# A change to a kernel

A Trainium2 kernel in raw Bass. Each change is traced through the code before it is run; then its result is given, and at the end why.

## The inputs

From the reference program:

~~~python
kernel_name = 'mk_decoder_postln_d1_seqx_r4_8f1ff5'
~~~

The reference program's inputs, by name, type and shape:

~~~text
x: float32 [32, 256, 256]
ctx_1024: float32 [32, 256, 256]
mask_BxS2_bk1: bool [32, 256]
L0_attn_ln1_w: float32 [4, 256]
L0_attn_conv_w: float32 [4, 256, 4]
L0_attn_conv_b: float32 [4, 256]
L0_attn_wi: float32 [4, 4, 64, 64]
L0_attn_wf: float32 [4, 4, 64, 64]
L0_attn_wz: float32 [4, 4, 64, 64]
L0_attn_wo: float32 [4, 4, 64, 64]
L0_attn_rker: float32 [4, 4, 64, 4, 64]
L0_attn_cell_b: float32 [4, 4, 4, 64]
L0_attn_gn_w: float32 [4, 256]
L0_attn_ln2_w: float32 [4, 256]
L0_attn_ff_up: float32 [4, 256, 672]
L0_attn_ff_down: float32 [4, 336, 256]
L0_attn_post_w: float32 [256]
L0_xattn_Wq: float32 [256, 1024]
L0_xattn_Wkv: float32 [256, 2048]
L0_xattn_Wo: float32 [1024, 256]
L0_xattn_bo: float32 [256]
L0_ffn_w_gate: float32 [1024, 256]
L0_ffn_w_up: float32 [1024, 256]
L0_ffn_w_down: float32 [256, 1024]
~~~

## The kernel

This version passes the check below. Parts that the changes do not touch are left out, as marked.

~~~python
from contextlib import ExitStack
import concourse.bass as bass
from concourse import mybir
F32 = mybir.dt.float32
F16 = mybir.dt.float16
BF16 = mybir.dt.bfloat16
U8 = mybir.dt.uint8
U32 = mybir.dt.uint32
ACT = mybir.ActivationFunctionType
ALU = mybir.AluOpType
AX_X = mybir.AxisListType.X
P = 128
B, S, D = 32, 256, 256
LAYERS, HEADS, DH, TAPS, UP = 4, 4, 64, 4, 336
HALF = D // P
GATES = 4
T = 8
CHUNKS = S // T
TOK = T * B
W = HALF * TOK
TURNS = CHUNKS + 2 * LAYERS
HIST = (TAPS - 1) * B
XFIRST = 2 * LAYERS + 1
XSLOTS = TURNS + XFIRST + 1
SPAN = (TURNS + 1) * T
FIRST = XFIRST * T
UT = 112
UTILES = UP // UT
FF_SCALE = 64.0
D_MIN = -40.0
GW = LAYERS * HALF * B
EPS = 1e-5
NEVER = -1e30
AHEADS, ADH = 16, 64
INNER = AHEADS * ADH
APAIRS = AHEADS // 2
FF = 1024
KT = S // P
CLIP = 5.0
SCALE = ADH ** -0.5
ROUND = 1.5 * 2.0 ** 23
ENGINES, DMA = 4, 16
LOG_EXP = "natural_log_exp_and_others"
def build(nc, a, out):
    x1 = nc.dram_tensor("x1_scratch", [P, HALF, B, SPAN], F32, kind="Internal").ap()
# ... lines 46 to 49 left out
def slstm(nc, ctx, a, x1):
    def sb(name, shape, dt=F32):
        return ctx.enter_context(nc.sbuf_tensor(name, shape, dt))
    def sem(name):
        return ctx.enter_context(nc.semaphore(name))
    bank = ctx.enter_context(nc.psum_tensor("banks", [P, 8, 512], F32))
# ... lines 56 to 109 left out
    const_step = sem("constants_step")
# ... lines 111 to 144 left out
    LAST = LAYERS
    PARTS, CELL_OPS, GROW_OPS, OUT_OPS, RESETS = 5, 6, 2, 13, 4
    CONV_OPS, CONV_POOL = HALF * TAPS, 2 * TAPS
    EVACS = 2 * HALF
    HEAD_VAR = (2, 3, 4, 6)
    MEAN2, VAR2 = (2, 3, 4, 6), (2, 3, 6, 7)
    MEAN1, VAR1 = (7, 6, 3, 7), (7, 6, 3, 7)
    LAST_MEAN, LAST_VAR, OUT_MEAN, OUT_VAR = 5, 5, 3, 7
    def half(buf, l, h):
        return buf[:, l, h * TOK:(h + 1) * TOK]
    def halves(buf, l):
        return buf[:, l, :].rearrange("p (h n) -> p h n", h=HALF)
# ... lines 157 to 168 left out
    loads = [(ln1, a["ln1"]), (ln2, a["ln2"]), (gn, a["gn_w"]), (conv_w, a["conv_w"]), (conv_b, a["conv_b"]),
             (cell_b, a["cell_b"])]
    rk_tmp = cen
    UPS, DOWNS = HALF * 2 * UP, UTILES * D
# ... lines 173 to 398 left out
            def silu(l):
                if l == 2:
                    act.wait_ge(conv2_step, CONV_OPS)
                if l == 3:
                    act.wait_ge(conv3_step, CONV_POOL)
                nc.scalar.activation(xs[:, l, :], xs[:, l, :], ACT.Silu).then_inc(xs_ready, 1)
# ... lines 405 to 440 left out
            def rstds(items, banks, at, n, e, var_ready, log_done, done):
                for l in items:
                    act.wait_ge(var_ready, l + 1)
                    log_var(l, banks[l], at, n, e, log_done)
                for l in items:
                    act.wait_ge(log_done, l + 1)
                    exp_half(l, at, n, done)
# ... lines 448 to 645 left out
            def residual(l):
                if l == 0:
                    dve.wait_ge(x_copied, DMA)
                dve.wait_ge(down_ready, fed(l))
                nc.vector.scalar_tensor_tensor(out=xr[:, l + 1, :], in0=bank[:, up_bank(l), :], scalar=1 / FF_SCALE,
                                               in1=xm[:, l, :], op0=ALU.mult, op1=ALU.add).then_inc(xr_ready, 1)
# ... lines 652 to 887 left out
def attend_and_feed(nc, ctx, a, x1, out):
    def sb(name, shape, dt=F32):
        return ctx.enter_context(nc.sbuf_tensor(name, shape, dt))
    def sem(name):
        return ctx.enter_context(nc.semaphore(name))
    PER = 2
    PASSES = B // PER
    QT = S // P
    NS = APAIRS * KT
    RING = 4
    SCORES, UNITS, OUTB, FFB = 3, 5, 5, 6
    ROUNDS = 4
    bank = ctx.enter_context(nc.psum_tensor("banks2", [P, 8, 512], F32))
    wq = sb("wq", [P, HALF, INNER])
    wkv = sb("wkv", [P, HALF, 2 * INNER])
    wo = sb("wo", [P, APAIRS, D])
    bo = sb("bo", [P, D])
    ff_raw = sb("ff_raw", [P, 3, HALF * FF])
# ... lines 906 to 913 left out
    mask_u8 = mask_words[:].bitcast(U8).rearrange("p (k b) -> p k b", k=KT)
    top = sb("score_top", [P, KT, B])
    onesf = sb("ones_f32", [P, P])
    identf = sb("identity_f32", [P, P])
    onesb = sb("ones_bf16", [P, P], BF16)
    identb = sb("identity_bf16", [P, P], BF16)
    eps = sb("eps2", [P, 1])
    xb = sb("x1_features", [P, PER, HALF, S])
    cb = sb("context_features", [P, PER, HALF, S])
    qz = sb("q_by_head", [P, APAIRS, 2, S])
    kt_ = sb("k_features", [P, APAIRS, S])
    v = sb("v_tokens", [P, KT, INNER])
    pr = sb("scores", [P, RING, 2 * S])
    den = sb("denominator_log", [P, 2, S])
    ot = sb("attended", [P, APAIRS, S])
    xa = sb("x_plus_attended", [P, QT, D])
    x2 = sb("x2", [P, QT, D])
# ... lines 931 to 936 left out
    xqf = sb("x_rounded", [P, QT, D])
    xq = sb("x_quant", [P, QT, D], BF16)
    xqt = sb("x_quant_features", [P, QT, HALF, P], BF16)
    gate = sb("gate", [P, QT, FF])
    hf = sb("hidden_f32", [P, QT, FF])
# ... lines 942 to 945 left out
    w_loaded, const_step, consts, ones_ready, ident_ready = (sem("w2_loaded"), sem("const2_step"), sem("const2_ready"),
                                                            sem("ones2_ready"), sem("ident2_ready"))
    ff_sums, ff_ready, ff_op = sem("ff_sums_ready"), sem("ff_ready"), sem("ff_op")
    first_loaded, pass_go, pass_begun = sem("first_batches_loaded"), sem("pass_go"), sem("pass_begun")
    pass_sems = []
    def psem(name):
        pass_sems.append(sem(name))
        return pass_sems[-1]
    in_loaded, out_stored, pass_done = psem("batch_loaded"), psem("result_stored"), psem("pass_done")
    q_ready, q_evac = psem("q_ready"), psem("q_evac")
    k_ready, k_evac = psem("k_ready"), psem("k_evac")
    v_ready, v_evac = psem("v_ready"), psem("v_evac")
    s_ready, clip_done, exp_done = psem("s_ready"), psem("clip_done"), psem("exp_done")
    av_done, den_step, ot_done = psem("av_done"), psem("den_step"), psem("ot_done")
    att_ready, xa_done, mv_done, inputs_used = psem("att_ready"), psem("xa_done"), psem("mv_done"), psem("inputs_used")
    rstd_step, x2_done, quant_step = psem("rstd_step"), psem("x2_done"), psem("quant_step")
# ... lines 962 to 966 left out
    numbers = [s.num for s in pass_sems]
    pass_range = range(numbers[0], numbers[-1] + 1)
    assert numbers == list(pass_range)
    WLOADS = 8
    QUANT = 7
    with nc.Block() as block:
        @block.sync
        def _(sp):
            for dst, src in ((wq[:], a["wq"]), (wkv[:], a["wkv"]), (wo[:], a["wo"]), (bo[:], a["bo"].broadcast_to([P, D])),
                             (mask_words[:], a["mask"]), (ff_raw[:, 0], a["w_gate"]), (ff_raw[:, 1], a["w_up"]),
                             (ff_raw[:, 2], a["w_down"])):
                sp.dma_start(dst, src).then_inc(w_loaded, DMA)
            for j in range(PER):
                sp.dma_start(xb[:, j], x1[:, :, j, FIRST:FIRST + S]).then_inc(first_loaded, DMA)
                sp.dma_start(cb[:, j], a["ctx"][:, :, j]).then_inc(first_loaded, DMA)
            sp.wait_ge(first_loaded, 2 * PER * DMA)
            sp.sem_inc(pass_go, 1)
            def load_next(nxt, j):
                sp.wait_ge(inputs_used, j + 1)
                sp.dma_start(xb[:, j], x1[:, :, bass.ds(nxt, 1), FIRST:FIRST + S].rearrange(
                    "p h o s -> p h (o s)")).then_inc(in_loaded, DMA)
                sp.dma_start(cb[:, j], a["ctx"][:, :, bass.ds(nxt, 1)].rearrange("p h o s -> p h (o s)")).then_inc(in_loaded, DMA)
            def store(batch, j):
                for tt in range(QT):
                    sp.wait_ge(res_done, j * QT + tt + 1)
                    sp.dma_start(out[bass.ds(batch, 1), tt * P:(tt + 1) * P, :].rearrange("o t d -> t (o d)"),
                                 res[:, j, tt]).then_inc(out_stored, DMA)
            def end_pass(stores, loads):
                sp.wait_ge(out_stored, stores * QT * DMA)
                if loads:
                    sp.wait_ge(in_loaded, 2 * PER * DMA)
                sp.wait_ge(pass_done, 3)
                sp.sem_clear(pass_range)
                sp.sem_inc(pass_go, 1)
            load_next(PER, 0)
            load_next(PER + 1, 1)
            store(0, 1)
            end_pass(1, True)
            with sp.Fori(0, PASSES - 2) as k:
                load_next(k * PER + 2 * PER, 0)
                store(k * PER + (PER - 1), 0)
                load_next(k * PER + (2 * PER + 1), 1)
                store(k * PER + PER, 1)
                end_pass(PER, True)
            store(B - PER - 1, 0)
            store(B - PER, 1)
            end_pass(PER, False)
            store(B - 1, 0)
            sp.wait_ge(out_stored, QT * DMA)
        @block.gpsimd
        def _(pool):
            nc.gpsimd.memset(onesf[:], 1.0).then_inc(ones_ready, 1)
            nc.gpsimd.memset(onesb[:], 1.0).then_inc(ones_ready, 1)
            pool.wait_ge(ones_ready, 2)
            for i_, o_ in ((identf, onesf), (identb, onesb)):
                nc.gpsimd.affine_select(out=i_[:], in_=o_[:], compare_op=ALU.is_equal, fill=0.0, base=0,
                                        pattern=[[1, P]], channel_multiplier=-1).then_inc(ident_ready, 1)
        @block.tensor
        def _(pe):
            def unit(j, u):
                b = u % UNITS
                if u >= UNITS:
                    o = u - UNITS
                    if o < RING:
                        pe.wait_ge(q_evac, 2 * (RING * j + o + 1))
                    else:
                        pe.wait_ge(k_evac, RING * (j - 1) + o + 1)
                elif j > 0 and u < SCORES:
                    pe.wait_ge(clip_done, NS * j)
                elif j > 0:
                    pe.wait_ge(ot_done, APAIRS * j)
                n = u % RING
                if u < 2 * RING:
                    src, w_ = (xb, wq) if u < RING else (cb, wkv)
                    for i in range(2):
                        for h in range(HALF):
                            mm = nc.tensor.matmul(bank[:, b, i * S:(i + 1) * S], w_[:, h, (2 * n + i) * P:(2 * n + i + 1) * P],
                                                  src[:, j, h, :], start=h == 0, stop=h == HALF - 1)
                    mm.then_inc(q_ready if u < RING else k_ready, 1)
                else:
                    kt, c = n // 2, n % 2
                    for h in range(HALF):
                        mm = nc.tensor.matmul(bank[:, b, :], cb[:, j, h, kt * P:(kt + 1) * P],
                                              wkv[:, h, INNER + c * 512:INNER + (c + 1) * 512], start=h == 0, stop=h == HALF - 1)
                    mm.then_inc(v_ready, 1)
            def scores(j, i):
                pair, kt = i // KT, i % KT
                if i == 0:
                    pe.wait_ge(q_evac, 2 * RING * (j + 1))
                    pe.wait_ge(k_evac, RING * (j + 1))
                    pe.wait_ge(v_evac, RING * (j + 1))
                if i >= SCORES:
                    pe.wait_ge(clip_done, NS * j + i - SCORES + 1)
                nc.tensor.matmul(bank[:, i % SCORES, :], kt_[:, pair, kt * P:(kt + 1) * P],
                                 qz[:, pair].rearrange("p a s -> p (a s)"), start=True, stop=True).then_inc(s_ready, 1)
            def attend(j, pair):
                b = SCORES + pair % 2
                if pair >= 2:
                    pe.wait_ge(ot_done, APAIRS * j + pair - 1)
                for kt in range(KT):
                    i = pair * KT + kt
                    pe.wait_ge(exp_done, NS * j + i + 1)
                    for hh in range(2):
                        r = slice(ADH * hh, ADH * (hh + 1))
                        e = pr[:, i % RING, hh * S:(hh + 1) * S]
                        head = (2 * pair + hh) * ADH
                        nc.tensor.matmul(bank[r, b, 0:S], v[:, kt, head:head + ADH], e, start=kt == 0, stop=False,
                                         skip_group_check=True)
                    for hh in range(2):
                        r = slice(ADH * hh, ADH * (hh + 1))
                        e = pr[:, i % RING, hh * S:(hh + 1) * S]
                        mm = nc.tensor.matmul(bank[r, b, S:2 * S], onesf[:, 0:ADH], e, start=False, stop=kt == KT - 1,
                                              skip_group_check=True)
                mm.then_inc(av_done, 1)
            def out_region(tt):
                return bank[:, OUTB, tt * D:(tt + 1) * D]
# ... lines 1083 to 1106 left out
            def feed_in(j, r):
                tt, c = r // 2, r % 2
                if r == 0:
                    pe.wait_ge(xqt_done, QT * (j + 1))
                else:
                    pe.wait_ge(h_done, ROUNDS * j + r)
                for m in range(2):
                    w_ = ff_t[:, m, :].rearrange("p (h n) -> p h n", h=HALF)
                    for h in range(HALF):
                        mm = nc.tensor.matmul(bank[:, FFB + m, :], xqt[:, tt, h, :], w_[:, h, c * 512:(c + 1) * 512],
                                              start=h == 0, stop=h == HALF - 1)
                mm.then_inc(gu_ready, 1)
# ... lines 1119 to 1125 left out
            def feed_out(j):
                for tt in range(QT):
# ... lines 1128 to 1132 left out
                    mm.then_inc(down_ready, 1)
            pe.wait_ge(w_loaded, DMA * WLOADS)
            pe.wait_ge(ident_ready, 2)
            pe.wait_ge(ff_op, 3)
            nc.tensor.matmul(bank[:, 7, 0:3], onesf[:], ff_part[:], start=True, stop=True).then_inc(ff_sums, 1)
            pe.wait_ge(ff_ready, 1)
            pe.wait_ge(consts, 1)
            with pe.Fori(0, PASSES) as k:
                pe.wait_ge(pass_go, k + 1)
                pe.sem_inc(pass_begun, 1)
                for j in range(PER):
                    for u in range(5):
                        unit(j, u)
                    transpose_x(j)
                    unit(j, 5)
                    feed_in(j, 0)
                    unit(j, 6)
                    feed_in(j, 1)
                    unit(j, 7)
                    feed_in(j, 2)
                    unit(j, 8)
                    feed_in(j, 3)
                    for u in range(9, 12):
                        unit(j, u)
                    residual(j)
                    for i in range(SCORES):
                        scores(j, i)
# ... lines 1160 to 1180 left out
        def _(act):
            def exps(j, i):
                act.wait_ge(clip_done, NS * j + i + 1)
                nc.scalar.activation(pr[:, i % RING, :], pr[:, i % RING, :], ACT.Exp, scale=SCALE).then_inc(exp_done, 1)
            def rstds(j, var_done, step, src):
                for tt in range(QT):
                    act.wait_ge(var_done, 2 * QT * j + QT + tt + 1)
                    nc.scalar.activation(rstd[:, tt, :], mv[:, tt, 1:2], ACT.Ln, bias=eps[:]).then_inc(step, 1)
                for tt in range(QT):
                    act.wait_ge(step, 2 * QT * j + tt + 1)
                    nc.scalar.activation(rstd[:, tt, :], rstd[:, tt, :], ACT.Exp, scale=-0.5).then_inc(step, 1)
            def x_features(j):
                for tt in range(QT):
                    act.wait_ge(xqt_ready, QT * j + tt + 1)
                    nc.scalar.activation(xqt[:, tt].rearrange("p h n -> p (h n)"), bank[:, FFB + tt, :].bitcast(BF16)[:, 0:D],
                                         ACT.Copy).then_inc(xqt_done, 1)
            def silu(j, r):
                tt, c = r // 2, r % 2
                act.wait_ge(gu_ready, ROUNDS * j + r + 1)
                nc.scalar.activation(gate[:, tt, c * 512:(c + 1) * 512], bank[:, FFB, :], ACT.Silu,
                                     scale=deq[:, tt, 0:1]).then_inc(gate_done, 1)
            def h_features(j):
                for tt in range(QT):
                    act.wait_ge(hqt_ready, QT * j + tt + 1)
                    nc.scalar.activation(hqt[:, tt].rearrange("p c n -> p (c n)"), bank[:, FFB + tt, :].bitcast(BF16),
                                         ACT.Copy).then_inc(hqt_done, 1)
            def query(j, n):
                act.wait_ge(q_ready, RING * j + n + 1)
                for hh in range(2):
                    r = slice(ADH * hh, ADH * (hh + 1))
                    nc.scalar.activation(qz[r, 2 * n:2 * n + 2, hh, :], bank[r, n % UNITS, :].rearrange("p (i s) -> p i s", i=2),
                                         ACT.Copy).then_inc(q_evac, 1)
            def value(j, n):
                act.wait_ge(v_ready, RING * j + n + 1)
                nc.scalar.activation(v[:, n // 2, (n % 2) * 512:(n % 2 + 1) * 512], bank[:, (2 * RING + n) % UNITS, :],
                                     ACT.Copy).then_inc(v_evac, 1)
            act.wait_ge(consts, 1)
            with act.Fori(0, PASSES) as k:
                act.wait_ge(pass_go, k + 1)
                act.sem_inc(pass_begun, 1)
                nc.scalar.preload_act_table_set(LOG_EXP)
                for j in range(PER):
                    rstds(j, mv_done, rstd_step, mv)
                    nc.scalar.preload_act_table(ACT.Silu)
                    for n in range(RING):
                        query(j, n)
                    x_features(j)
                    for r in range(3):
                        silu(j, r)
                    value(j, 0)
                    silu(j, 3)
                    nc.scalar.preload_act_table_set(LOG_EXP)
                    for n in range(1, RING):
                        value(j, n)
                    for i in range(SCORES):
                        exps(j, i)
                    for pair in range(APAIRS):
                        act.wait_ge(av_done, APAIRS * j + pair + 1)
                        if pair >= 2:
                            act.wait_ge(ot_done, APAIRS * j + pair - 1)
                        nc.scalar.activation(den[:, pair % 2, :], bank[:, SCORES + pair % 2, S:2 * S], ACT.Ln).then_inc(den_step, 1)
                        act.wait_ge(den_step, 2 * (APAIRS * j + pair) + 1)
                        nc.scalar.activation(den[:, pair % 2, :], den[:, pair % 2, :], ACT.Exp, scale=-1.0).then_inc(den_step, 1)
                        for i in range(2 * pair + SCORES, min(2 * pair + SCORES + 2, NS)):
                            exps(j, i)
# ... lines 1246 to 1260 left out
        @block.vector
        def _(dve):
            def clip(j, i, k):
                kt = i % KT
                dve.wait_ge(s_ready, NS * j + i + 1)
                if i >= RING:
                    dve.wait_ge(av_done, APAIRS * j + (i - RING) // KT + 1)
                elif j > 0:
                    dve.wait_ge(av_done, APAIRS * j)
                t_ = top[:, kt, bass.ds(k * PER + j, 1)]
                nc.vector.tensor_scalar(pr[:, i % RING, :], bank[:, i % SCORES, :], t_, -CLIP / SCALE, ALU.min, ALU.max).then_inc(clip_done, 1)
            def mean_var(j, src, src_done, done):
                for tt in range(QT):
                    if src_done is not None:
                        dve.wait_ge(src_done, QT * j + tt + 1)
                    elif j > 0:
                        dve.wait_ge(xa_done, QT * (j - 1) + tt + 1)
                    nc.vector.bn_stats(stat[:, tt, :], src[:, tt, :]).then_inc(done, 1)
                for tt in range(QT):
                    dve.wait_ge(done, 2 * QT * j + tt + 1)
                    nc.vector.bn_aggr(mv[:, tt, :], stat[:, tt, :]).then_inc(done, 1)
            def normalise(j, dst, src, step, done):
                for tt in range(QT):
                    dve.wait_ge(step, 2 * QT * j + QT + tt + 1)
                    nc.vector.tensor_scalar(dst[:, tt, :], src[:, tt, :], mv[:, tt, 0:1], rstd[:, tt, 0:1], ALU.subtract,
                                            ALU.mult).then_inc(done, 1)
            def quantise(j, stages, src, rounded, dst, src_done, step, c0, c1):
                def after(n, tt):
                    dve.wait_ge(step, QUANT * QT * j + (n - 1) * QT + tt + 1)
                for n in stages:
                    for tt in range(QT):
                        if n == 1:
                            dve.wait_ge(src_done[0], src_done[1] * (QT * j + tt + 1))
                            op = nc.vector.tensor_reduce(amax[:, tt, :], src[:, tt, :], AX_X, ALU.max, apply_absolute_value=True)
                        elif n == 2:
                            after(1, tt)
                            op = nc.vector.tensor_scalar(amax[:, tt, :], amax[:, tt, :], 1e-5, None, ALU.max)
                        elif n == 3:
                            after(2, tt)
                            op = nc.vector.reciprocal(q127[:, tt, :], amax[:, tt, :])
                        elif n == 4:
                            after(3, tt)
                            op = nc.vector.tensor_scalar(q127[:, tt, :], q127[:, tt, :], 127.0, None, ALU.mult)
                        elif n == 5:
                            op = nc.vector.tensor_scalar(deq[:, tt, c0:c1], ff_step[:, c0:c1], amax[:, tt, 0:1], None, ALU.mult)
                        elif n == 6:
                            after(4, tt)
                            op = nc.vector.tensor_scalar(rounded[:, tt, :], src[:, tt, :], q127[:, tt, 0:1], ROUND, ALU.mult, ALU.add)
                        else:
                            after(6, tt)
                            op = nc.vector.tensor_scalar(dst[:, tt, :], rounded[:, tt, :], -ROUND, 127.0, ALU.add, ALU.min)
                        op.then_inc(step, 1)
            def quantise_x(j):
                quantise(j, range(1, QUANT + 1), x2, xqf, xq, (x2_done, 1), quant_step, 0, 2)
            def quantise_h(j, stages):
                quantise(j, stages, hf, gate, hq, (h_done, ROUNDS // QT), hquant_step, 2, 3)
            def key(j, n):
                dve.wait_ge(k_ready, RING * j + n + 1)
                nc.vector.tensor_copy(kt_[:, 2 * n:2 * n + 2, :].rearrange("p i s -> p (i s)"),
                                      bank[:, (RING + n) % UNITS, :]).then_inc(k_evac, 1)
            def gated(j, r):
                tt, c = r // 2, r % 2
                dve.wait_ge(gate_done, ROUNDS * j + r + 1)
                nc.vector.scalar_tensor_tensor(out=hf[:, tt, c * 512:(c + 1) * 512], in0=bank[:, FFB + 1, :], scalar=deq[:, tt, 1:2],
                                               in1=gate[:, tt, c * 512:(c + 1) * 512], op0=ALU.mult, op1=ALU.mult).then_inc(h_done, 1)
            def fed(j):
                for tt in range(QT):
                    dve.wait_ge(down_ready, QT * j + tt + 1)
                    nc.vector.scalar_tensor_tensor(out=z[:, tt, :], in0=bank[:, FFB + tt, 0:D], scalar=deq[:, tt, 2:3],
                                                   in1=x2[:, tt, :], op0=ALU.mult, op1=ALU.add).then_inc(z_done, 1)
                mean_var(j, z, z_done, zmv_done)
            nc.vector.memset(qz[:], 0.0).then_inc(const_step, 1)
            nc.vector.memset(eps[:], EPS).then_inc(const_step, 1)
            nc.vector.memset(xa[:], 0.0).then_inc(const_step, 1)
            dve.wait_ge(w_loaded, DMA * WLOADS)
            nc.vector.tensor_scalar(top[:], mask_u8, 2 * CLIP / SCALE, -CLIP / SCALE, ALU.mult, ALU.add).then_inc(const_step, 1)
            for m in range(3):
                nc.vector.tensor_reduce(ff_part[:, m:m + 1], ff_raw[:, m, :], AX_X, ALU.add, apply_absolute_value=True).then_inc(ff_op, 1)
            dve.wait_ge(ff_sums, 1)
            nc.vector.tensor_scalar(ff_mean[:], bank[:, 7, 0:3], 1.0 / (D * FF), 1e-5, ALU.mult, ALU.max).then_inc(ff_op, 1)
            dve.wait_ge(ff_op, 4)
            nc.vector.reciprocal(ff_scale[:], ff_mean[:]).then_inc(ff_op, 1)
            nc.vector.tensor_scalar(ff_step[:], ff_mean[:], 1.0 / 127.0, None, ALU.mult).then_inc(ff_op, 1)
            dve.wait_ge(ff_op, 6)
            for m in range(3):
                nc.vector.tensor_scalar(ff_above[:], ff_raw[:, m, :], ff_scale[:, m:m + 1], 0.5, ALU.mult, ALU.is_gt).then_inc(ff_op, 1)
                nc.vector.tensor_scalar(ff_below[:], ff_raw[:, m, :], ff_scale[:, m:m + 1], -0.5, ALU.mult, ALU.is_lt).then_inc(ff_op, 1)
                dve.wait_ge(ff_op, 8 + 3 * m)
                nc.vector.tensor_tensor(ff_t[:, m, :], ff_above[:], ff_below[:], ALU.subtract).then_inc(ff_op, 1)
                dve.wait_ge(ff_op, 9 + 3 * m)
            dve.wait_ge(const_step, 4)
            dve.sem_inc(ff_ready, 1)
            dve.sem_inc(consts, 2)
            with dve.Fori(0, PASSES) as k:
                dve.wait_ge(pass_go, k + 1)
                dve.sem_inc(pass_begun, 1)
                for j in range(PER):
                    mean_var(j, xa, None, mv_done)
                    normalise(j, x2, xa, rstd_step, x2_done)
                    quantise_x(j)
                    key(j, 0)
                    key(j, 1)
                    gated(j, 0)
                    key(j, 2)
                    gated(j, 1)
                    key(j, 3)
                    gated(j, 2)
                    gated(j, 3)
                    for i in range(SCORES):
                        clip(j, i, k)
                    for pair in range(APAIRS):
# ... lines 1372 to 1387 left out
                dve.sem_inc(pass_done, 1)
            dve.wait_ge(pass_go, PASSES + 1)
            dve.sem_inc(pass_begun, 1)
            mean_var(0, xa, None, mv_done)
            normalise(0, x2, xa, rstd_step, x2_done)
            quantise_x(0)
            for r in range(ROUNDS):
                gated(0, r)
            quantise_h(0, range(1, QUANT + 1))
            fed(0)
            normalise(0, res[:, 0], z, zrstd_step, res_done)
def kernel(**inputs):
# ... lines 1400 to 1433 left out
    aps = {n: nc.dram_tensor(f"in_{n}", v.shape, mybir.dt.from_np(v.dtype), kind="ExternalInput").ap() for n, v in arrays.items()}
    out = nc.dram_tensor("out", [B, S, D], F32, kind="ExternalOutput").ap()
# ... lines 1436 to 1439 left out
~~~

## The check

Each version is built for the chip and then run in the instruction-level simulator with its race detector on. The run must end, and the outputs must be finite and agree with the reference within bounds. A version can fail by a data race, a semaphore race, a deadlock, NaN or inf, wrong values, a read of memory that it has not written, or a refusal by the build. The simulator fills memory that was never written with NaN and refuses most reads of bytes that still belong to an earlier tile.

## Change 1, to the kernel above

~~~diff
--- before.py
+++ after.py
@@ -1,3 +1,4 @@
+import math
 from contextlib import ExitStack
 import concourse.bass as bass
 from concourse import mybir
@@ -895,11 +896,13 @@
     QT = S // P
     NS = APAIRS * KT
     RING = 4
-    SCORES, UNITS, OUTB, FFB = 3, 5, 5, 6
-    ROUNDS = 4
+    SCORES, UBANKS, OUTB, FFB = 3, 5, 5, 6
+    ROUNDS, UNITS = 4, 12
+    W_SCALE, P_SCALE = 16.0, 256.0
+    S_SCALE = SCALE / W_SCALE ** 2
     bank = ctx.enter_context(nc.psum_tensor("banks2", [P, 8, 512], F32))
-    wq = sb("wq", [P, HALF, INNER])
-    wkv = sb("wkv", [P, HALF, 2 * INNER])
+    w_hi = sb("qkv_weights_hi", [P, 3, HALF, INNER], F16)
+    w_lo = sb("qkv_weights_lo", [P, 3, HALF, INNER], F16)
     wo = sb("wo", [P, APAIRS, D])
     bo = sb("bo", [P, D])
     ff_raw = sb("ff_raw", [P, 3, HALF * FF])
@@ -917,13 +920,18 @@
     identf = sb("identity_f32", [P, P])
     onesb = sb("ones_bf16", [P, P], BF16)
     identb = sb("identity_bf16", [P, P], BF16)
+    ones16 = sb("ones_f16", [P, ADH], F16)
     eps = sb("eps2", [P, 1])
+    log_scale = sb("log_prob_scale", [P, 1])
     xb = sb("x1_features", [P, PER, HALF, S])
     cb = sb("context_features", [P, PER, HALF, S])
-    qz = sb("q_by_head", [P, APAIRS, 2, S])
-    kt_ = sb("k_features", [P, APAIRS, S])
-    v = sb("v_tokens", [P, KT, INNER])
+    xc_hi = sb("batch_inputs_hi", [P, PER, 2, HALF, S], F16)
+    xc_lo = sb("batch_inputs_lo", [P, PER, 2, HALF, S], F16)
+    q_hi, q_lo = sb("q_hi", [P, APAIRS, S], F16), sb("q_lo", [P, APAIRS, S], F16)
+    k_hi, k_lo = sb("k_hi", [P, APAIRS, S], F16), sb("k_lo", [P, APAIRS, S], F16)
+    v_hi, v_lo = sb("v_hi", [P, KT, INNER], F16), sb("v_lo", [P, KT, INNER], F16)
     pr = sb("scores", [P, RING, 2 * S])
+    p_hi, p_lo = sb("probs_hi", [P, RING, 2 * S], F16), sb("probs_lo", [P, RING, 2 * S], F16)
     den = sb("denominator_log", [P, 2, S])
     ot = sb("attended", [P, APAIRS, S])
     xa = sb("x_plus_attended", [P, QT, D])
@@ -947,14 +955,14 @@
                                                             sem("ones2_ready"), sem("ident2_ready"))
     ff_sums, ff_ready, ff_op = sem("ff_sums_ready"), sem("ff_ready"), sem("ff_op")
     first_loaded, pass_go, pass_begun = sem("first_batches_loaded"), sem("pass_go"), sem("pass_begun")
+    first_split, w_split = sem("first_batch_split"), sem("weights_split")
     pass_sems = []
     def psem(name):
         pass_sems.append(sem(name))
         return pass_sems[-1]
-    in_loaded, out_stored, pass_done = psem("batch_loaded"), psem("result_stored"), psem("pass_done")
-    q_ready, q_evac = psem("q_ready"), psem("q_evac")
-    k_ready, k_evac = psem("k_ready"), psem("k_evac")
-    v_ready, v_evac = psem("v_ready"), psem("v_evac")
+    in_loaded = [psem(f"batch_loaded{j}") for j in range(PER)]
+    out_stored, pass_done, in_split = psem("result_stored"), psem("pass_done"), psem("inputs_split")
+    unit_ready, hi_done, lo_done, p_lo_done = psem("unit_ready"), psem("unit_hi_done"), psem("unit_lo_done"), psem("p_lo_done")
     s_ready, clip_done, exp_done = psem("s_ready"), psem("clip_done"), psem("exp_done")
     av_done, den_step, ot_done = psem("av_done"), psem("den_step"), psem("ot_done")
     att_ready, xa_done, mv_done, inputs_used = psem("att_ready"), psem("xa_done"), psem("mv_done"), psem("inputs_used")
@@ -967,12 +975,20 @@
     numbers = [s.num for s in pass_sems]
     pass_range = range(numbers[0], numbers[-1] + 1)
     assert numbers == list(pass_range)
-    WLOADS = 8
+    WLOADS = 9
+    w_tmp = [b[:].rearrange("p a n -> p (a n)") for b in (gate, hf, pr)]
+    def unit_parts(u):
+        n = u % RING
+        if u < 2 * RING:
+            return [b[:, 2 * n:2 * n + 2, :].rearrange("p i s -> p (i s)") for b in ((q_hi, q_lo) if u < RING else (k_hi, k_lo))]
+        return [b[:, n // 2, (n % 2) * 512:(n % 2 + 1) * 512] for b in (v_hi, v_lo)]
     QUANT = 7
     with nc.Block() as block:
         @block.sync
         def _(sp):
-            for dst, src in ((wq[:], a["wq"]), (wkv[:], a["wkv"]), (wo[:], a["wo"]), (bo[:], a["bo"].broadcast_to([P, D])),
+            for dst, src in ((w_tmp[0].rearrange("p (h n) -> p h n", h=HALF), a["wq"]),
+                             (w_tmp[1].rearrange("p (h n) -> p h n", h=HALF), a["wkv"][:, :, 0:INNER]),
+                             (w_tmp[2].rearrange("p (h n) -> p h n", h=HALF), a["wkv"][:, :, INNER:]), (wo[:], a["wo"]), (bo[:], a["bo"].broadcast_to([P, D])),
                              (mask_words[:], a["mask"]), (ff_raw[:, 0], a["w_gate"]), (ff_raw[:, 1], a["w_up"]),
                              (ff_raw[:, 2], a["w_down"])):
                 sp.dma_start(dst, src).then_inc(w_loaded, DMA)
@@ -984,33 +1000,35 @@
             def load_next(nxt, j):
                 sp.wait_ge(inputs_used, j + 1)
                 sp.dma_start(xb[:, j], x1[:, :, bass.ds(nxt, 1), FIRST:FIRST + S].rearrange(
-                    "p h o s -> p h (o s)")).then_inc(in_loaded, DMA)
-                sp.dma_start(cb[:, j], a["ctx"][:, :, bass.ds(nxt, 1)].rearrange("p h o s -> p h (o s)")).then_inc(in_loaded, DMA)
+                    "p h o s -> p h (o s)")).then_inc(in_loaded[j], DMA)
+                sp.dma_start(cb[:, j], a["ctx"][:, :, bass.ds(nxt, 1)].rearrange("p h o s -> p h (o s)")).then_inc(in_loaded[j], DMA)
             def store(batch, j):
                 for tt in range(QT):
                     sp.wait_ge(res_done, j * QT + tt + 1)
                     sp.dma_start(out[bass.ds(batch, 1), tt * P:(tt + 1) * P, :].rearrange("o t d -> t (o d)"),
                                  res[:, j, tt]).then_inc(out_stored, DMA)
-            def end_pass(stores, loads):
+            def end_pass(stores):
                 sp.wait_ge(out_stored, stores * QT * DMA)
-                if loads:
-                    sp.wait_ge(in_loaded, 2 * PER * DMA)
-                sp.wait_ge(pass_done, 3)
+                for j in range(PER):
+                    sp.wait_ge(in_loaded[j], 2 * DMA)
+                sp.wait_ge(pass_done, ENGINES)
                 sp.sem_clear(pass_range)
                 sp.sem_inc(pass_go, 1)
             load_next(PER, 0)
             load_next(PER + 1, 1)
             store(0, 1)
-            end_pass(1, True)
+            end_pass(1)
             with sp.Fori(0, PASSES - 2) as k:
                 load_next(k * PER + 2 * PER, 0)
                 store(k * PER + (PER - 1), 0)
                 load_next(k * PER + (2 * PER + 1), 1)
                 store(k * PER + PER, 1)
-                end_pass(PER, True)
+                end_pass(PER)
+            load_next(B - PER, 0)
             store(B - PER - 1, 0)
+            load_next(B - 1, 1)
             store(B - PER, 1)
-            end_pass(PER, False)
+            end_pass(PER)
             store(B - 1, 0)
             sp.wait_ge(out_stored, QT * DMA)
         @block.gpsimd
@@ -1021,62 +1039,93 @@
             for i_, o_ in ((identf, onesf), (identb, onesb)):
                 nc.gpsimd.affine_select(out=i_[:], in_=o_[:], compare_op=ALU.is_equal, fill=0.0, base=0,
                                         pattern=[[1, P]], channel_multiplier=-1).then_inc(ident_ready, 1)
+            def split_inputs(j, step, n):
+                for m, src in enumerate((xb, cb)):
+                    nc.gpsimd.tensor_copy(xc_hi[:, j, m], src[:, j]).then_inc(step, 1)
+                    pool.wait_ge(step, n + 2 * m + 1)
+                    nc.gpsimd.tensor_tensor(xc_lo[:, j, m], src[:, j], xc_hi[:, j, m], ALU.subtract).then_inc(step, 1)
+            def probs_lo(j, i):
+                pool.wait_ge(exp_done, 2 * (NS * j + i + 1))
+                nc.gpsimd.tensor_tensor(p_lo[:, i % RING, :], pr[:, i % RING, :], p_hi[:, i % RING, :], ALU.subtract).then_inc(p_lo_done, 1)
+            pool.wait_ge(first_loaded, 2 * PER * DMA)
+            split_inputs(0, first_split, 0)
+            with pool.Fori(0, PASSES) as k:
+                pool.wait_ge(pass_go, k + 1)
+                pool.sem_inc(pass_begun, 1)
+                split_inputs(1, in_split, 0)
+                for i in range(NS):
+                    probs_lo(0, i)
+                pool.wait_ge(unit_ready, UNITS)
+                pool.wait_ge(in_loaded[0], 2 * DMA)
+                split_inputs(0, in_split, 4)
+                for i in range(NS):
+                    probs_lo(1, i)
+                pool.wait_ge(p_lo_done, PER * NS)
+                pool.wait_ge(in_split, 8)
+                pool.sem_inc(pass_done, 1)
         @block.tensor
         def _(pe):
             def unit(j, u):
-                b = u % UNITS
-                if u >= UNITS:
-                    o = u - UNITS
-                    if o < RING:
-                        pe.wait_ge(q_evac, 2 * (RING * j + o + 1))
-                    else:
-                        pe.wait_ge(k_evac, RING * (j - 1) + o + 1)
+                b = u % UBANKS
+                if u == 0 and j > 0:
+                    pe.wait_ge(in_split, 4)
+                if u >= UBANKS:
+                    pe.wait_ge(lo_done, UNITS * j + u - UBANKS + 1)
                 elif j > 0 and u < SCORES:
                     pe.wait_ge(clip_done, NS * j)
                 elif j > 0:
                     pe.wait_ge(ot_done, APAIRS * j)
-                n = u % RING
-                if u < 2 * RING:
-                    src, w_ = (xb, wq) if u < RING else (cb, wkv)
+                m, n = u // RING, u % RING
+                src = 0 if m == 0 else 1
+                parts = ((w_hi, xc_hi), (w_lo, xc_hi), (w_hi, xc_lo))
+                if m < 2:
                     for i in range(2):
-                        for h in range(HALF):
-                            mm = nc.tensor.matmul(bank[:, b, i * S:(i + 1) * S], w_[:, h, (2 * n + i) * P:(2 * n + i + 1) * P],
-                                                  src[:, j, h, :], start=h == 0, stop=h == HALF - 1)
-                    mm.then_inc(q_ready if u < RING else k_ready, 1)
+                        for part, (w_, x_) in enumerate(parts):
+                            for h in range(HALF):
+                                mm = nc.tensor.matmul(bank[:, b, i * S:(i + 1) * S],
+                                                      w_[:, m, h, (2 * n + i) * P:(2 * n + i + 1) * P], x_[:, j, src, h, :],
+                                                      start=part == 0 and h == 0, stop=part == 2 and h == HALF - 1)
                 else:
                     kt, c = n // 2, n % 2
-                    for h in range(HALF):
-                        mm = nc.tensor.matmul(bank[:, b, :], cb[:, j, h, kt * P:(kt + 1) * P],
-                                              wkv[:, h, INNER + c * 512:INNER + (c + 1) * 512], start=h == 0, stop=h == HALF - 1)
-                    mm.then_inc(v_ready, 1)
+                    for part, (w_, x_) in enumerate(parts):
+                        for h in range(HALF):
+                            mm = nc.tensor.matmul(bank[:, b, :], x_[:, j, src, h, kt * P:(kt + 1) * P],
+                                                  w_[:, m, h, c * 512:(c + 1) * 512], start=part == 0 and h == 0,
+                                                  stop=part == 2 and h == HALF - 1)
+                mm.then_inc(unit_ready, 1)
             def scores(j, i):
-                pair, kt = i // KT, i % KT
+                pair, hh = i // 2, i % 2
+                r = slice(ADH * hh, ADH * (hh + 1))
                 if i == 0:
-                    pe.wait_ge(q_evac, 2 * RING * (j + 1))
-                    pe.wait_ge(k_evac, RING * (j + 1))
-                    pe.wait_ge(v_evac, RING * (j + 1))
+                    pe.wait_ge(lo_done, UNITS * (j + 1))
                 if i >= SCORES:
                     pe.wait_ge(clip_done, NS * j + i - SCORES + 1)
-                nc.tensor.matmul(bank[:, i % SCORES, :], kt_[:, pair, kt * P:(kt + 1) * P],
-                                 qz[:, pair].rearrange("p a s -> p (a s)"), start=True, stop=True).then_inc(s_ready, 1)
+                for kt in range(KT):
+                    for part, (k_, q_) in enumerate(((k_hi, q_hi), (k_lo, q_hi), (k_hi, q_lo))):
+                        mm = nc.tensor.matmul(bank[:, i % SCORES, kt * S:(kt + 1) * S], k_[r, pair, kt * P:(kt + 1) * P],
+                                              q_[r, pair, :], start=part == 0, stop=part == 2)
+                mm.then_inc(s_ready, 1)
             def attend(j, pair):
                 b = SCORES + pair % 2
                 if pair >= 2:
                     pe.wait_ge(ot_done, APAIRS * j + pair - 1)
-                for kt in range(KT):
-                    i = pair * KT + kt
-                    pe.wait_ge(exp_done, NS * j + i + 1)
-                    for hh in range(2):
-                        r = slice(ADH * hh, ADH * (hh + 1))
-                        e = pr[:, i % RING, hh * S:(hh + 1) * S]
-                        head = (2 * pair + hh) * ADH
-                        nc.tensor.matmul(bank[r, b, 0:S], v[:, kt, head:head + ADH], e, start=kt == 0, stop=False,
-                                         skip_group_check=True)
-                    for hh in range(2):
-                        r = slice(ADH * hh, ADH * (hh + 1))
-                        e = pr[:, i % RING, hh * S:(hh + 1) * S]
-                        mm = nc.tensor.matmul(bank[r, b, S:2 * S], onesf[:, 0:ADH], e, start=False, stop=kt == KT - 1,
-                                              skip_group_check=True)
+                for low in range(2):
+                    if low:
+                        pe.wait_ge(p_lo_done, NS * j + 2 * pair + 2)
+                    else:
+                        pe.wait_ge(exp_done, 2 * (NS * j + 2 * pair + 1) + 1)
+                    p_ = p_lo if low else p_hi
+                    for kt in range(KT):
+                        for v_ in ((v_hi,) if low else (v_hi, v_lo)):
+                            for hh in range(2):
+                                head = 2 * pair + hh
+                                nc.tensor.matmul(bank[ADH * hh:ADH * (hh + 1), b, 0:S], v_[:, kt, head * ADH:(head + 1) * ADH],
+                                                 p_[:, head % RING, kt * S:(kt + 1) * S], start=low == 0 and kt == 0 and v_ is v_hi,
+                                                 stop=False, skip_group_check=True)
+                        for hh in range(2):
+                            mm = nc.tensor.matmul(bank[ADH * hh:ADH * (hh + 1), b, S:2 * S], ones16[:],
+                                                  p_[:, (2 * pair + hh) % RING, kt * S:(kt + 1) * S], start=False,
+                                                  stop=low == 1 and kt == KT - 1, skip_group_check=True)
                 mm.then_inc(av_done, 1)
             def out_region(tt):
                 return bank[:, OUTB, tt * D:(tt + 1) * D]
@@ -1137,23 +1186,24 @@
             nc.tensor.matmul(bank[:, 7, 0:3], onesf[:], ff_part[:], start=True, stop=True).then_inc(ff_sums, 1)
             pe.wait_ge(ff_ready, 1)
             pe.wait_ge(consts, 1)
+            pe.wait_ge(first_split, 4)
             with pe.Fori(0, PASSES) as k:
                 pe.wait_ge(pass_go, k + 1)
                 pe.sem_inc(pass_begun, 1)
                 for j in range(PER):
-                    for u in range(5):
+                    for u in range(6):
                         unit(j, u)
                     transpose_x(j)
-                    unit(j, 5)
+                    unit(j, 6)
                     feed_in(j, 0)
-                    unit(j, 6)
+                    unit(j, 7)
                     feed_in(j, 1)
-                    unit(j, 7)
+                    unit(j, 8)
                     feed_in(j, 2)
-                    unit(j, 8)
+                    unit(j, 9)
                     feed_in(j, 3)
-                    for u in range(9, 12):
-                        unit(j, u)
+                    unit(j, 10)
+                    unit(j, 11)
                     residual(j)
                     for i in range(SCORES):
                         scores(j, i)
@@ -1181,7 +1231,9 @@
         def _(act):
             def exps(j, i):
                 act.wait_ge(clip_done, NS * j + i + 1)
-                nc.scalar.activation(pr[:, i % RING, :], pr[:, i % RING, :], ACT.Exp, scale=SCALE).then_inc(exp_done, 1)
+                nc.scalar.activation(p_hi[:, i % RING, :], pr[:, i % RING, :], ACT.Exp, scale=S_SCALE, bias=log_scale[:]).then_inc(exp_done, 1)
+                act.wait_ge(exp_done, 2 * (NS * j + i) + 1)
+                nc.scalar.activation(pr[:, i % RING, :], pr[:, i % RING, :], ACT.Exp, scale=S_SCALE, bias=log_scale[:]).then_inc(exp_done, 1)
             def rstds(j, var_done, step, src):
                 for tt in range(QT):
                     act.wait_ge(var_done, 2 * QT * j + QT + tt + 1)
@@ -1204,16 +1256,11 @@
                     act.wait_ge(hqt_ready, QT * j + tt + 1)
                     nc.scalar.activation(hqt[:, tt].rearrange("p c n -> p (c n)"), bank[:, FFB + tt, :].bitcast(BF16),
                                          ACT.Copy).then_inc(hqt_done, 1)
-            def query(j, n):
-                act.wait_ge(q_ready, RING * j + n + 1)
-                for hh in range(2):
-                    r = slice(ADH * hh, ADH * (hh + 1))
-                    nc.scalar.activation(qz[r, 2 * n:2 * n + 2, hh, :], bank[r, n % UNITS, :].rearrange("p (i s) -> p i s", i=2),
-                                         ACT.Copy).then_inc(q_evac, 1)
-            def value(j, n):
-                act.wait_ge(v_ready, RING * j + n + 1)
-                nc.scalar.activation(v[:, n // 2, (n % 2) * 512:(n % 2 + 1) * 512], bank[:, (2 * RING + n) % UNITS, :],
-                                     ACT.Copy).then_inc(v_evac, 1)
+            def unit_hi(j, u):
+                act.wait_ge(unit_ready, UNITS * j + u + 1)
+                if u == 0 and j > 0:
+                    act.wait_ge(av_done, APAIRS * j)
+                nc.scalar.activation(unit_parts(u)[0], bank[:, u % UBANKS, :], ACT.Copy).then_inc(hi_done, 1)
             act.wait_ge(consts, 1)
             with act.Fori(0, PASSES) as k:
                 act.wait_ge(pass_go, k + 1)
@@ -1222,23 +1269,23 @@
                 for j in range(PER):
                     rstds(j, mv_done, rstd_step, mv)
                     nc.scalar.preload_act_table(ACT.Silu)
-                    for n in range(RING):
-                        query(j, n)
+                    for u in range(6):
+                        unit_hi(j, u)
                     x_features(j)
-                    for r in range(3):
+                    for r in range(ROUNDS):
+                        unit_hi(j, 6 + r)
                         silu(j, r)
-                    value(j, 0)
-                    silu(j, 3)
                     nc.scalar.preload_act_table_set(LOG_EXP)
-                    for n in range(1, RING):
-                        value(j, n)
+                    for u in range(10, UNITS):
+                        unit_hi(j, u)
                     for i in range(SCORES):
                         exps(j, i)
                     for pair in range(APAIRS):
                         act.wait_ge(av_done, APAIRS * j + pair + 1)
                         if pair >= 2:
                             act.wait_ge(ot_done, APAIRS * j + pair - 1)
-                        nc.scalar.activation(den[:, pair % 2, :], bank[:, SCORES + pair % 2, S:2 * S], ACT.Ln).then_inc(den_step, 1)
+                        nc.scalar.activation(den[:, pair % 2, :], bank[:, SCORES + pair % 2, S:2 * S], ACT.Ln,
+                                             scale=W_SCALE).then_inc(den_step, 1)
                         act.wait_ge(den_step, 2 * (APAIRS * j + pair) + 1)
                         nc.scalar.activation(den[:, pair % 2, :], den[:, pair % 2, :], ACT.Exp, scale=-1.0).then_inc(den_step, 1)
                         for i in range(2 * pair + SCORES, min(2 * pair + SCORES + 2, NS)):
@@ -1261,14 +1308,15 @@
         @block.vector
         def _(dve):
             def clip(j, i, k):
-                kt = i % KT
                 dve.wait_ge(s_ready, NS * j + i + 1)
                 if i >= RING:
                     dve.wait_ge(av_done, APAIRS * j + (i - RING) // KT + 1)
                 elif j > 0:
                     dve.wait_ge(av_done, APAIRS * j)
-                t_ = top[:, kt, bass.ds(k * PER + j, 1)]
-                nc.vector.tensor_scalar(pr[:, i % RING, :], bank[:, i % SCORES, :], t_, -CLIP / SCALE, ALU.min, ALU.max).then_inc(clip_done, 1)
+                t_ = top[:, :, bass.ds(k * PER + j, 1)].broadcast_to([P, KT, S])
+                nc.vector.scalar_tensor_tensor(out=pr[:, i % RING, :].rearrange("p (k s) -> p k s", k=KT),
+                                               in0=bank[:, i % SCORES, :].rearrange("p (k s) -> p k s", k=KT),
+                                               scalar=-CLIP / S_SCALE, in1=t_, op0=ALU.max, op1=ALU.min).then_inc(clip_done, 1)
             def mean_var(j, src, src_done, done):
                 for tt in range(QT):
                     if src_done is not None:
@@ -1310,14 +1358,14 @@
                             after(6, tt)
                             op = nc.vector.tensor_scalar(dst[:, tt, :], rounded[:, tt, :], -ROUND, 127.0, ALU.add, ALU.min)
                         op.then_inc(step, 1)
-            def quantise_x(j):
-                quantise(j, range(1, QUANT + 1), x2, xqf, xq, (x2_done, 1), quant_step, 0, 2)
+            def quantise_x(j, stages):
+                quantise(j, stages, x2, xqf, xq, (x2_done, 1), quant_step, 0, 2)
             def quantise_h(j, stages):
                 quantise(j, stages, hf, gate, hq, (h_done, ROUNDS // QT), hquant_step, 2, 3)
-            def key(j, n):
-                dve.wait_ge(k_ready, RING * j + n + 1)
-                nc.vector.tensor_copy(kt_[:, 2 * n:2 * n + 2, :].rearrange("p i s -> p (i s)"),
-                                      bank[:, (RING + n) % UNITS, :]).then_inc(k_evac, 1)
+            def unit_lo(j, u):
+                hi, lo = unit_parts(u)
+                dve.wait_ge(hi_done, UNITS * j + u + 1)
+                nc.vector.tensor_tensor(lo, bank[:, u % UBANKS, :], hi, ALU.subtract).then_inc(lo_done, 1)
             def gated(j, r):
                 tt, c = r // 2, r % 2
                 dve.wait_ge(gate_done, ROUNDS * j + r + 1)
@@ -1329,11 +1377,19 @@
                     nc.vector.scalar_tensor_tensor(out=z[:, tt, :], in0=bank[:, FFB + tt, 0:D], scalar=deq[:, tt, 2:3],
                                                    in1=x2[:, tt, :], op0=ALU.mult, op1=ALU.add).then_inc(z_done, 1)
                 mean_var(j, z, z_done, zmv_done)
-            nc.vector.memset(qz[:], 0.0).then_inc(const_step, 1)
+            nc.vector.memset(ones16[:], 1.0).then_inc(const_step, 1)
+            nc.vector.memset(log_scale[:], math.log(P_SCALE)).then_inc(const_step, 1)
             nc.vector.memset(eps[:], EPS).then_inc(const_step, 1)
             nc.vector.memset(xa[:], 0.0).then_inc(const_step, 1)
             dve.wait_ge(w_loaded, DMA * WLOADS)
-            nc.vector.tensor_scalar(top[:], mask_u8, 2 * CLIP / SCALE, -CLIP / SCALE, ALU.mult, ALU.add).then_inc(const_step, 1)
+            nc.vector.tensor_scalar(top[:], mask_u8, 2 * CLIP / S_SCALE, -CLIP / S_SCALE, ALU.mult, ALU.add).then_inc(const_step, 1)
+            for m in range(3):
+                hi, lo = (w[:, m].rearrange("p h n -> p (h n)") for w in (w_hi, w_lo))
+                nc.vector.tensor_scalar(hi, w_tmp[m], W_SCALE, None, ALU.mult).then_inc(w_split, 1)
+                dve.wait_ge(w_split, 2 * m + 1)
+                nc.vector.scalar_tensor_tensor(out=lo, in0=w_tmp[m], scalar=W_SCALE, in1=hi, op0=ALU.mult,
+                                               op1=ALU.subtract).then_inc(w_split, 1)
+            dve.wait_ge(w_split, 6)
             for m in range(3):
                 nc.vector.tensor_reduce(ff_part[:, m:m + 1], ff_raw[:, m, :], AX_X, ALU.add, apply_absolute_value=True).then_inc(ff_op, 1)
             dve.wait_ge(ff_sums, 1)
@@ -1348,7 +1404,7 @@
                 dve.wait_ge(ff_op, 8 + 3 * m)
                 nc.vector.tensor_tensor(ff_t[:, m, :], ff_above[:], ff_below[:], ALU.subtract).then_inc(ff_op, 1)
                 dve.wait_ge(ff_op, 9 + 3 * m)
-            dve.wait_ge(const_step, 4)
+            dve.wait_ge(const_step, 5)
             dve.sem_inc(ff_ready, 1)
             dve.sem_inc(consts, 2)
             with dve.Fori(0, PASSES) as k:
@@ -1356,16 +1412,18 @@
                 dve.sem_inc(pass_begun, 1)
                 for j in range(PER):
                     mean_var(j, xa, None, mv_done)
+                    unit_lo(j, 0)
                     normalise(j, x2, xa, rstd_step, x2_done)
-                    quantise_x(j)
-                    key(j, 0)
-                    key(j, 1)
-                    gated(j, 0)
-                    key(j, 2)
-                    gated(j, 1)
-                    key(j, 3)
-                    gated(j, 2)
-                    gated(j, 3)
+                    quantise_x(j, range(1, 6))
+                    unit_lo(j, 1)
+                    unit_lo(j, 2)
+                    quantise_x(j, range(6, QUANT + 1))
+                    for u in range(3, 7):
+                        unit_lo(j, u)
+                    for r in range(ROUNDS):
+                        gated(j, r)
+                        unit_lo(j, 7 + r)
+                    unit_lo(j, 11)
                     for i in range(SCORES):
                         clip(j, i, k)
                     for pair in range(APAIRS):
@@ -1390,7 +1448,7 @@
             dve.sem_inc(pass_begun, 1)
             mean_var(0, xa, None, mv_done)
             normalise(0, x2, xa, rstd_step, x2_done)
-            quantise_x(0)
+            quantise_x(0, range(1, QUANT + 1))
             for r in range(ROUNDS):
                 gated(0, r)
             quantise_h(0, range(1, QUANT + 1))
~~~

### Trace

1. Hunks in order.
- `import math`; constants `UBANKS=5`, `UNITS=12`, `W_SCALE=16`, `P_SCALE=256`, `S_SCALE`.
- SBUF: `wq`, `wkv`, `qz`, `kt_`, `v` go; fp16 hi/lo pairs for weights, inputs, q, k, v and probabilities arrive, with `ones16` and `log_scale`.
- Semaphores: `first_split`, `w_split`, `in_loaded[j]`, `in_split`, `unit_ready`, `hi_done`, `lo_done`, `p_lo_done`; six `q/k/v` ones go.
- `WLOADS=9`, `w_tmp` over `gate`, `hf`, `pr`; `unit_parts`.
- SP: nine loads, `end_pass` waits per slot and for `ENGINES`; last pass now loads too.
- Pool: new loop with input splits and `probs_lo`.
- PE: `unit`, `scores`, `attend` and unit order.
- ACT: `exps` doubled, `unit_hi`, `Ln` scale.
- DVE: `clip`, `unit_lo`, weight split, `const_step` 5, new order, `quantise_x` with stages.

2. Weight staging. Each `w_tmp` view holds 2048 fp32: gate 2*1024, hf 2*1024, pr 4*512, equal to HALF*INNER. Loads: wq, two wkv halves, wo, bo, mask, three ff weights = 9, matching `WLOADS`. DVE waits 144, then for m=0 writes hi (1), waits 1, writes lo (2); m=1 gives 3 and waits 3; m=2 gives 5 and waits 5, ending at 6. Can `gate`, `hf` or `pr` be overwritten too early? ACT waits `consts`, incremented after `dve.wait_ge(w_split, 6)`; DVE's own `clip` and `gated` come later still. Closed. `const_step` receives ones16, log_scale, eps, xa, top = 5.

3. Space. Removed: 8+16+16+8+8 = 56 KiB. Added: weights 24, xc 8, q 8, k 8, v 8, p 8 = 64 KiB plus about 132 bytes. The growth is about 8 KiB. Some declarations are left out, so an exact total cannot be formed; the printed shapes plus those implied by use (`ff_t`, `hq`, `hqt`, `z`, `res`) come to roughly 175-185 KiB against the about 208 KiB the Trainium skill's SBUF page gives.

4. Input splits. Before the loop Pool waits `first_loaded` 64 and performs four steps on slot 0 (waits 1, 3); PE waits `first_split` 4. In a pass, slot 1 takes `in_split` to 4 and PE `unit(1,0)` waits 4. Slot 0 for the next pass waits `unit_ready` 12 (all PE reads of xc slot 0 are finished) and `in_loaded[0]` 32 (both DMAs complete), then waits 5 and 7, ending at 8. Can SP overwrite `xb[:,1]` under Pool's read? `load_next` waits `inputs_used` 2; its increment is in a left-out line (residual), but the constant and its place on PE are untouched by the diff, and unit(1,0) already waited `in_split` 4. For slot 0 the Pool read finished before `pass_done`. In the last pass, loads of batches 30 and 31 are in bounds, so Pool's wait on `in_loaded[0]` is met there too.

5. Pass end. Pool waits exp_done for its last item, 2*(16+15+1)=64, and `p_lo_done` 32, `in_split` 8. The last `hi_done` (24) is waited by DVE, `lo_done` 24 by PE `scores(1,0)`, `unit_ready` 24 by ACT. Both `in_loaded` counts are waited by SP at 32. Thus each new pass semaphore is settled before `sem_clear`, and `pass_done` expects four engines, Pool being the new one. `numbers` stays consecutive because every pass semaphore comes through `psem`.

6. Units and banks. Unit 5 uses bank 0 and waits `lo_done` 1; unit 7, bank 2, waits 3; unit 11, bank 1, waits 7; for j=1 unit 11 waits 19. `unit_lo` waits `hi_done`, so ACT and DVE reads of one bank are ordered, and PE follows both. For j=1, units 0-2 wait `clip_done` 16 and units 3-4 `ot_done` 8. The two i groups in one bank are sequential; per the Trainium skill's PSUM page a later start clears bits, not data, and the first group is complete. DVE subtract takes one PSUM input and one SBUF input, which is legal.

7. Could the new order deadlock? DVE `mean_var`, `unit_lo(0)`; ACT `rstds` needs only mv_done, then hi 0; lo 0 frees unit 5. DVE normalise and quantise 1-5, lo 1, 2, stages 6-7; this precedes lo 3. ACT does hi 0..5, then `x_features`, which needs PE's transpose after unit 5 and the finished quantisation: available. PE unit 6 needs lo_done 2: available. ACT hi 6, silu 0; DVE lo 3..6, gated 0, lo 7; PE unit 7 needs 3, feed_in 1 needs h_done 1. Last round: unit 9 needs 5, feed_in 3, silu 3, gated 3, lo 10 (unit 10 needs 6), lo 11. The chain advances. DVE has 1+2+4+4+1 = 12 unit_lo calls; ACT 6+4+2 = 12.

8. Reuse of q, k, v parts at j=1: `unit_hi(1,0)` waits `av_done` 8, which follows all scores and attends of j=0; `unit_lo` follows `hi_done`. The next pass is behind `pass_go`.

9. Scores. i is now the head; `k_[r,pair,kt]` and `q_[r,pair]` share partitions 0-63 or 64-127. Do different row tiles meet in one bank? The PSUM page warns of this. Heads i and i+1 use banks i%3 and (i+1)%3; head i+3 returns to the bank only after `clip_done` i+1. Closed. The kt groups both use one row tile. The clip uses top `[P,KT,1]` broadcast to `[P,KT,S]`, matching the bank's kt-major columns. Masked: min(max(x,-C),-C) = -C, unmasked the usual clip, as before.

10. Probability ring. ACT writes p_hi (odd count), waits it, then rewrites pr (even). PE high part of pair 0 waits 3, of pair 7 at j=0 waits 31; Pool item i waits 2(i+1); PE low part waits p_lo_done 2pair+2. `clip(4)` waits av_done 1, which comes after the low matmuls, so pr, p_hi and p_lo slot 0 are all free. Pool's probs_lo(1,*) sits behind `in_loaded[0]`, but SP's slot-0 load is first in the pass and needs only residual(0), so no cycle arises. The interleaving of PE attends is left out; dependencies still need scores 2pair and 2pair+1, as before.

11. Attend flags. For each half, v_hi at kt=0 starts; it clears the bits of its own two quadrants, so the first sum matmul with start=False overwrites. v_lo and p_lo parts accumulate. Sums use p_hi once and p_lo once per kt, matching hi*hi, hi*lo, lo*hi for v. Column slices S:2S are disjoint from 0:S.

12. Arithmetic. q and k each carry 16; S_SCALE divides by 256. exp(5)*256 is about 38,000, below fp16's 65,504; exp(-5)*256 is about 1.7. v carries 16 and Ln takes 16*sum, so the reciprocal cancels 16 and 256 cancels between numerator and denominator. Dropped lo*lo terms are near 2^-22 relative. Weights times 16 keep residues mostly representable. The new Pool operands (xb, cb, xc, pr, p_hi, p_lo) are all SBUF, legal for GpSimd.

13. Forecast. No fault follows from the printed lines. The riskiest new access is Pool rewriting xc slot 0 in mid-pass while PE is busy; `pool.wait_ge(unit_ready, UNITS)` together with `in_loaded[0]` at 32 closes it. Residual risk lies in the unseen SBUF declarations and the quantisation's sensitivity to small differences. A pass is expected.

Verdict before the run: it passes the check (chance of passing: 84 in 100).

### Result

The version passed the check.

## Why change 1 passed

A near version failed with a data race:

~~~text
PsumBankConflict: PSUM bank conflict (core 0): PE WRITE(banks2) and the earlier PE WRITE(banks2) both use PSUM bank 0, partitions 0-31, and nothing orders them: the earlier instruction is PE instruction #44048 and engine PE is only synchronized with PE instructions through #44043. PSUM collision: two Tensor Engine matmuls from different row tiles (stationary operands at SBUF partitions 0 and 64, tiling mode 64x128) write the same PSUM bank quadrant (partitions 0-127 and 0-127) without ordering. The PE array runs different row tiles of one tiling mode concurrently; on trn2 this is NRT error 1004 (PSUM_COLLISION) at 4 or more fp32 columns per matmul and silently wrong sums at 1-2 columns.
[cut]
~~~

From that version to this one (the hunks that bear on the fault; one other is left out):

~~~diff
--- before.py
+++ after.py
@@ -1095,14 +1095,14 @@
                 mm.then_inc(unit_ready, 1)
             def scores(j, i):
-                pair, kt = i // KT, i % KT
+                pair, hh = i // 2, i % 2
+                r = slice(ADH * hh, ADH * (hh + 1))
                 if i == 0:
                     pe.wait_ge(lo_done, UNITS * (j + 1))
                 if i >= SCORES:
                     pe.wait_ge(clip_done, NS * j + i - SCORES + 1)
-                for part, (k_, q_) in enumerate(((k_hi, q_hi), (k_lo, q_hi), (k_hi, q_lo))):
-                    for hh in range(2):
-                        r = slice(ADH * hh, ADH * (hh + 1))
-                        mm = nc.tensor.matmul(bank[:, i % SCORES, hh * S:(hh + 1) * S], k_[r, pair, kt * P:(kt + 1) * P],
-                                              q_[r, pair, :], start=part == 0 and hh == 0, stop=part == 2, skip_group_check=True)
+                for kt in range(KT):
+                    for part, (k_, q_) in enumerate(((k_hi, q_hi), (k_lo, q_hi), (k_hi, q_lo))):
+                        mm = nc.tensor.matmul(bank[:, i % SCORES, kt * S:(kt + 1) * S], k_[r, pair, kt * P:(kt + 1) * P],
+                                              q_[r, pair, :], start=part == 0, stop=part == 2)
                 mm.then_inc(s_ready, 1)
             def attend(j, pair):
@@ -1111,21 +1111,20 @@
                     pe.wait_ge(ot_done, APAIRS * j + pair - 1)
                 for low in range(2):
+                    if low:
+                        pe.wait_ge(p_lo_done, NS * j + 2 * pair + 2)
+                    else:
+                        pe.wait_ge(exp_done, 2 * (NS * j + 2 * pair + 1) + 1)
+                    p_ = p_lo if low else p_hi
                     for kt in range(KT):
-                        i = pair * KT + kt
-                        if low:
-                            pe.wait_ge(p_lo_done, NS * j + i + 1)
-                        else:
-                            pe.wait_ge(exp_done, 2 * (NS * j + i) + 1)
-                        p_ = p_lo if low else p_hi
                         for v_ in ((v_hi,) if low else (v_hi, v_lo)):
                             for hh in range(2):
-                                head = (2 * pair + hh) * ADH
-                                nc.tensor.matmul(bank[ADH * hh:ADH * (hh + 1), b, 0:S], v_[:, kt, head:head + ADH],
-                                                 p_[:, i % RING, hh * S:(hh + 1) * S], start=low == 0 and kt == 0 and v_ is v_hi,
+                                head = 2 * pair + hh
+                                nc.tensor.matmul(bank[ADH * hh:ADH * (hh + 1), b, 0:S], v_[:, kt, head * ADH:(head + 1) * ADH],
+                                                 p_[:, head % RING, kt * S:(kt + 1) * S], start=low == 0 and kt == 0 and v_ is v_hi,
                                                  stop=False, skip_group_check=True)
                         for hh in range(2):
                             mm = nc.tensor.matmul(bank[ADH * hh:ADH * (hh + 1), b, S:2 * S], ones16[:],
-                                                  p_[:, i % RING, hh * S:(hh + 1) * S], start=False, stop=low == 1 and kt == KT - 1,
-                                                  skip_group_check=True)
+                                                  p_[:, (2 * pair + hh) % RING, kt * S:(kt + 1) * S], start=False,
+                                                  stop=low == 1 and kt == KT - 1, skip_group_check=True)
                 mm.then_inc(av_done, 1)
             def out_region(tt):
@@ -1310,5 +1309,4 @@
         def _(dve):
             def clip(j, i, k):
-                kt = i % KT
                 dve.wait_ge(s_ready, NS * j + i + 1)
                 if i >= RING:
@@ -1316,6 +1314,8 @@
                 elif j > 0:
                     dve.wait_ge(av_done, APAIRS * j)
-                t_ = top[:, kt, bass.ds(k * PER + j, 1)]
-                nc.vector.tensor_scalar(pr[:, i % RING, :], bank[:, i % SCORES, :], t_, -CLIP / S_SCALE, ALU.min, ALU.max).then_inc(clip_done, 1)
+                t_ = top[:, :, bass.ds(k * PER + j, 1)].broadcast_to([P, KT, S])
+                nc.vector.scalar_tensor_tensor(out=pr[:, i % RING, :].rearrange("p (k s) -> p k s", k=KT),
+                                               in0=bank[:, i % SCORES, :].rearrange("p (k s) -> p k s", k=KT),
+                                               scalar=-CLIP / S_SCALE, in1=t_, op0=ALU.max, op1=ALU.min).then_inc(clip_done, 1)
             def mean_var(j, src, src_done, done):
                 for tt in range(QT):
~~~

The easiest place to break was `scores`. Its operands sit at `r = slice(ADH * hh, ADH * (hh + 1))`, so the contraction uses SBUF partitions 0-63 or 64-127, which are two row tiles of the PE array.

The near version looped `for hh in range(2)` inside one call and wrote both halves of `bank[:, i % SCORES, ...]`. Different columns do not help. The message names stationary operands at partitions 0 and 64, mode 64x128 and bank 0, and says row tiles of one mode run concurrently. The message does not name the lines, but among the printed matmuls only those of `scores` have stationary operands at both starts and write bank 0; `attend` contracts over all 128 partitions and writes banks 3 and 4. The rule comes from the message, and the Trainium skill's PSUM page agrees: row tiles may not access one bank at the same time, and software must order them.

Here `pair, hh = i // 2, i % 2` gives each call one head, so all six matmuls of a bank share a row tile. The neighbouring head uses another bank. Head i+3 has the other parity and returns to the same bank, but `pe.wait_ge(clip_done, NS * j + i - SCORES + 1)` holds it until the earlier head was clipped, which itself followed `s_ready`. `attend` and `clip` follow the new layout: `head % RING`, columns `kt * S`, and `top` broadcast over S.

On a chip. No chip run of this version is shown, and a pass in the simulator leaves that open.

The trace in hindsight. The forecast was right. Step 9 decided it: it asked whether different row tiles meet in one bank and closed this with one head per bank and the `clip_done` wait. Step 13 ranked Pool's rewrite of `xc` slot 0 as the riskiest access, while the near run shows the risk was in `scores`. The pass settles, for the simulator, the open doubts over space (step 3) and over the quantisation's sensitivity (step 13). Step 4 relied on the left-out increment of `inputs_used`, step 10 on the left-out interleaving of `attend`, and step 3 on unseen declarations. One hunk between the near version and this one is left out, so what it changes is not shown here.

To carry over. When a matmul's contraction is cut to 64 partitions at start 0 or 64, list which row tiles of one tiling mode write each PSUM bank quadrant, and check that a bank quadrant holds one such row tile until a wait or an explicit drain separates it from the other; disjoint columns are not enough.
